# A change to a kernel

A Trainium2 kernel in raw Bass for eight cores. Each change is traced through the code before it is run; then its result is given, and at the end why.

## The inputs

From the reference program:

~~~python
kernel_name = 'mk_prb_d2_jaxref_1024_593dd6'
~~~

The reference program's inputs, by name, type and shape, before any split over the cores:

~~~text
L0_attn_x: float32 [8, 2048, 1024]
L0_attn_conv_w: float32 [1024, 1, 4]
L0_attn_conv_b: float32 [1024]
L0_attn_in_proj_w: float32 [320, 1024]
L0_attn_in_proj_b: float32 [320]
L0_attn_A_log: float32 [64]
L0_attn_out_proj_w: float32 [1024, 64]
L0_attn_out_proj_b: float32 [1024]
L0_ffn_gate_w: float32 [8, 1024]
L0_ffn_gate_bias: float32 [8]
L0_ffn_w1: float32 [8, 1024, 1024]
L0_ffn_w3: float32 [8, 1024, 1024]
L0_ffn_w2: float32 [8, 1024, 1024]
L0_ffn_sw1: float32 [2048, 1024]
L0_ffn_sw3: float32 [2048, 1024]
L0_ffn_sw2: float32 [1024, 2048]
L1_attn_Wq: float32 [1024, 1024]
L1_attn_Wk: float32 [1024, 1024]
L1_attn_Wv: float32 [1024, 1024]
L1_attn_Wo: float32 [1024, 1024]
L1_ffn_router_w: float32 [8, 1024]
L1_ffn_w1: float32 [8, 4096, 1024]
L1_ffn_b1: float32 [8, 4096]
L1_ffn_w2: float32 [8, 1024, 4096]
L1_ffn_b2: float32 [8, 1024]
~~~

## The kernel

This version passes the check below. Parts that the changes do not touch are left out, as marked.

~~~python
import numpy as np
from contextlib import ExitStack
import concourse.bass as bass
import concourse.mybir as mybir
from concourse.bass_utils import run_bass_kernel_spmd
F32 = mybir.dt.float32
BF16 = mybir.dt.bfloat16
I32 = mybir.dt.int32
AF = mybir.ActivationFunctionType
ALU = mybir.AluOpType
AX = mybir.AxisListType
D = 1024
T = 2048
KT = D // 128
NTT = T // 128
CW = 512
NCH = T // CW
# ... lines 18 to 20 left out
NPAIR = D // 128
NBLK = T // 64
F1 = 4 * D
NT = 23
NA = 2 * NT
CHK = 4096
L0ROWS = 6 * 128
# ... lines 28 to 32 left out
def build():
    nc = bass.Bass("TRN2", target_bir_lowering=False)
    def din(name, shape):
        return nc.dram_tensor(name, shape, F32, kind="ExternalInput").ap()
    def scratch(name, shape, dt):
        return nc.dram_tensor(name, shape, dt).ap()
    d_x = din("x", [T, D])
    d_y = nc.dram_tensor("y", [T, D], F32, kind="ExternalOutput").ap()
# ... lines 41 to 49 left out
    d_sh = din("shared", [2 * L0ROWS, CHK])
    d_w0 = din("l0w", [NE * L0ROWS, CHK])
    d_w1 = din("l1w", [NE * L1ROWS, CHK])
# ... lines 53 to 55 left out
    d_wo = din("wo", [128, KT * D])
    d_xn0 = scratch("s_xn0", [T, D], BF16)
    d_xm = scratch("s_xm", [T, D], F32)
    d_y0 = scratch("s_y0", [NT * 256, D], F32)
    d_x1 = scratch("s_x1", [T, D], F32)
    d_xn1 = scratch("s_xn1", [T, D], BF16)
    d_q = scratch("s_q", [D, T], BF16)
    d_k = scratch("s_k", [D, T], BF16)
    d_v = scratch("s_v", [T, D], BF16)
# ... lines 65 to 67 left out
    d_ot = scratch("s_ot", [D, T], BF16)
    with ExitStack() as top:
        et = top.enter_context
        def sem(name):
            return et(nc.semaphore(name))
# ... lines 73 to 77 left out
        def tsb(ctx, name, w, dt=F32, p=128):
            return ctx.enter_context(nc.sbuf_tensor(name, [p, w], dt))
# ... lines 80 to 99 left out
        wA = tsb(top, "wA", 8 * CHK, BF16)
        yb = wA[0:DS + 1, 6 * CHK:6 * CHK + T]
        outpw = wA[0:DS + 1, 6 * CHK + T:6 * CHK + T + D]
        w_row0 = sem("w_row0")
        w_row1 = sem("w_row1")
        tok0 = sem("tok0")
        tok1 = sem("tok1")
# ... lines 107 to 112 stand in the diff
            return g.indirect_dma_start(
                out=dst, out_offset=None, in_=table,
                in_offset=bass.IndirectOffsetOnAxis(ap=idx, axis=0),
                element_offset=off, bounds_check=bound, oob_is_err=False)
        def router_tables(ctx, rt):
# ... lines 118 to 124 left out
            r["tl"] = tsb(ctx, f"{rt}_tl", NE)
# ... lines 126 to 145 left out
        def per_tok1(ts, c0=0, w=NTT):
            return bass.AP(ts, c0, [[w, 128], [1, NTT], [1, 1]])
        def over_tok(ts):
            return bass.AP(ts, 0, [[NE, 128], [0, NTT], [1, NE]])
        def route_dve(v, l, r, n):
# ... lines 151 to 230 left out
                v.tensor_reduce(bass.AP(r["tl"], 0, [[NE, 128], [1, NE], [1, 1]]),
                                bass.AP(r["cnt"], 0, [[NE * NE, 128], [NE, NE], [1, NE]]),
                                axis=AX.X, op=ALU.add)
# ... lines 234 to 258 left out
            if n == 11:
# ... lines 260 to 272 left out
                v.scalar_tensor_tensor(r["sm"][:], r["et"][:], float(L1ROWS if l else L0ROWS), r["sm"][:],
# ... lines 274 to 280 left out
            if 12 <= n < 20:
# ... lines 282 to 284 left out
                for i in range(4):
# ... lines 286 to 288 left out
                    c0 = i * 2 * NA
                    v.tensor_scalar(r["oha"][q % 2][:, c0:c0 + NA], coli[:, 0:NA],
                                    r["abf"][:, j:j + 1], rowi[:, 0:1], ALU.is_equal, ALU.mult)
                    v.tensor_scalar(r["oha"][q % 2][:, c0 + NA:c0 + 2 * NA], coli[:, 0:NA],
# ... lines 293 to 318 left out
        def chunk_copy(g, dst, src, done):
            g.dma_start(out=dst, in_=src).then_inc(done, 16)
        TP = T + 4
# ... lines 322 to 325 left out
        def ln0_stage():
            with ExitStack() as ctx:
# ... lines 328 to 341 left out
                zr = tsb(ctx, "zr", T, F32, DS)
                br = tsb(ctx, "br", T, F32, DS)
                cr = tsb(ctx, "cr", T, F32, DS)
# ... lines 345 to 356 left out
                normed = lsem("n0_normed")
# ... lines 358 to 373 left out
                def _(s):
                    def store(q):
                        s.wait_ge(normed, q + 1)
                        s.dma_start(out=d_xn0[q * 128:(q + 1) * 128, :], in_=xnr[q % 3][:]).then_inc(xn_st[q % 3], 16)
                    for tt in range(NTT):
                        if tt >= 4:
                            s.wait_ge(normed, tt - 3)
# ... lines 381 to 393 left out
                def _(g):
# ... lines 395 to 402 left out
                    def part(ts, w, c0, a):
                        return bass.AP(ts, c0, [[KT * w, 128], [w, KT], [1, a]])
# ... lines 405 to 410 left out
                    g.drain()
                    g.tensor_copy(gwb[:], gw[:])
                    for j in range(DCONV):
                        g.tensor_tensor(bass.AP(gwt, j * KT * 3 * DS, [[DCONV * KT * 3 * DS, 128], [3 * DS, KT], [1, 3 * DS]]),
# ... lines 415 to 420 stand in the diff
                def _(t):
                    def logits(q):
                        t.wait_ge(evicted, q + 1)
                        for k in range(KT):
                            t.matmul(bank(7, 384 + q * NE, 384 + (q + 1) * NE), xcol(k, q * 128, (q + 1) * 128),
                                     gatew[:, k * NE:(k + 1) * NE], start=(k == 0), stop=(k == KT - 1))
                    def project(c):
# ... lines 428 to 438 left out
                        n = CW - 1 if c == NCH - 1 else CW
# ... lines 440 to 451 left out
                    for tt in range(NTT):
                        t.wait_ge(normed, tt + 1)
# ... lines 454 to 464 left out
                    project(NCH - 1)
                @blk.scalar
                def _(s):
# ... lines 468 to 490 left out
                    def soft(c):
                        if c == 0:
                            s.wait_ge(bias_r, 1)
                        if c == NCH - 1:
# ... lines 495 to 511 left out
                    proj_out(NCH - 1)
# ... lines 513 to 518 left out
                def _(v):
# ... lines 520 to 540 left out
                    def norm(tt):
# ... lines 542 to 549 left out
                        v.drain().then_inc(normed, 1)
# ... lines 551 to 585 left out
                    for c in range(NCH):
                        b = c % 2
                        cols = slice(c * CW, (c + 1) * CW)
                        if c == 2:
                            proj_out(3)
                            v.wait_ge(pev_a, NCH)
                            for dst, q in ((zr, 9), (br, 10), (cr, 11)):
                                v.tensor_scalar(dst[:, T - 1:T], sm[:, q:q + 1], -1.0, None, ALU.mult)
                            v.drain().then_inc(last_r, 1)
                        v.wait_ge(pev_a, c + 1)
                        v.tensor_scalar(t2[b][:], zr[:, cols], sm[:, 6:7], 0.0, ALU.add, ALU.max)
# ... lines 597 to 612 left out
                        v.scalar_tensor_tensor(t6[b][:], br[:, cols], sm[:, 7:8], t6[b][:], ALU.add, ALU.mult)
# ... lines 614 to 616 left out
                        v.drain()
                        v.scalar_tensor_tensor(yb[0:DS, cols], cr[:, cols], sm[:, 8:9], hs[b][:], ALU.add, ALU.mult)
                        v.drain().then_inc(state, 1)
        def w_up(w, which, fm, k):
# ... lines 621 to 627 stand in the diff
                  16: 12, 17: 13, 18: 14, 19: 15, 20: 16, 21: 17, 22: 18, 23: 19, 26: 20}
        def shared0_stage(wB, hs, xg):
            with ExitStack() as ctx:
                r = router_tables(ctx, "r0")
# ... lines 632 to 637 left out
                dn_mm = lsem("s0_dn")
                y_fr = lsem("s0_yfr")
# ... lines 640 to 644 left out
                def _(g):
                    last_w = g.to_reg(NE * L0ROWS - 1)
                    last_t = g.to_reg(T - 1)
                    g.wait_ge(w_row0, 1)
                    for j in range(6):
                        gather(g, wB[:, j * CHK:(j + 1) * CHK], d_w0, wrow_i[0][:, 0:1], last_w,
                               j * 128 * CHK).then_inc(wb_ld[j], 16)
# ... lines 652 to 670 left out
                def _(t):
                    g = d = 0
                    for kind, c in SH_ORDER:
                        if kind == "up":
                            for fm in range(KT):
# ... lines 676 to 678 left out
                                if c == 0:
                                    t.wait_ge(wa_ld[fm // 2], 16)
                                for which in range(2):
                                    for k in range(KT):
                                        mm = t.matmul(bank(2 * which + g % 2), w_up(wA, which, fm, k),
# ... lines 684 to 690 left out
                        else:
                            t.wait_ge(hdone, c + 1)
                            for j in (4, 5):
                                t.wait_ge(wa_ld[j], 16)
                            for tl in range(4):
                                for n in range(2):
                                    if d >= 3:
                                        t.wait_ge(y_fr, d - 2)
                                    for fm in range(KT):
                                        t.matmul(bank(4 + d % 3), hs[c % 2][:, fm * CW + tl * 128:fm * CW + (tl + 1) * 128],
                                                 w_dn(wA, fm, n), start=(fm == 0), stop=False)
                                    t.matmul(bank(4 + d % 3), yb[:, c * CW + tl * 128:c * CW + (tl + 1) * 128],
                                             outpw[:, n * CW:(n + 1) * CW], start=False, stop=True).then_inc(dn_mm, 1)
                                    d += 1
                @blk.scalar
                def _(s):
                    s.preload_act_table(AF.Silu)
                    for g in range(KT * NCH):
# ... lines 709 to 717 left out
                def _(v):
                    g = d = 0
                    for kind, c in SH_ORDER:
                        if kind == "up":
                            if c >= 2:
                                v.wait_ge(dn_mm, 8 * (c - 1))
# ... lines 724 to 731 left out
                        else:
                            for tl in range(4):
                                q = 4 * c + tl
                                v.wait_ge(a_ld[q % 3], 16 * (q // 3 + 1))
                                for n in range(2):
                                    v.wait_ge(dn_mm, d + 1)
                                    cols = slice(n * CW, (n + 1) * CW)
                                    v.tensor_add(acc[q % 3][:, cols], acc[q % 3][:, cols], bank(4 + d % 3)).then_inc(y_fr, 1)
                                    d += 1
                                v.drain().then_inc(row, 1)
        def routed0_stage(wB, hs, xg):
            with ExitStack() as ctx:
# ... lines 744 to 750 left out
                dn_mm = lsem("e0_dn")
                y_fr = lsem("e0_yfr")
                turned = lsem("e0_turned")
                xgt_cp = lsem("e0_xgtcp")
                y_st = [lsem(f"e0_yst{i}") for i in range(4)]
                blk = ctx.enter_context(nc.Block("routed0", no_gpsimd_drain=True))
                @blk.gpsimd
                def _(g):
                    last_w = g.to_reg(NE * L0ROWS - 1)
                    last_t = g.to_reg(T - 1)
                    for i in range(1, NT):
                        if i >= 2:
                            g.wait_ge(turned, 2 * (i - 1))
                        for tl in range(2):
                            gather(g, xg[i % 2][tl][:], d_xn0, tok_i[0][:, 2 * i + tl:2 * i + tl + 1],
                                   last_t).then_inc(xg_ld[i % 2], 16)
# ... lines 767 to 784 stand in the diff
                @blk.tensor
                def _(t):
                    def turn(i):
                        t.wait_ge(xg_ld[i % 2], 32 * (i // 2 + 1))
# ... lines 789 to 797 left out
                    for i in range(NT):
                        t.wait_ge(xgt_cp, 2 * (i + 1))
                        for j in range(4):
                            u = 4 * i + j
                            t.wait_ge(wb_ld[j], 16 * (i + 1))
# ... lines 803 to 809 left out
                                                      w_up(wB, which, 2 * j + f, k),
                                                      xgt[i % 2][:, k * 256:(k + 1) * 256],
                                                      start=(k == 0), stop=(k == KT - 1))
                            mm.then_inc(up_mm, 1)
# ... lines 814 to 823 stand in the diff
                                    mm = t.matmul(bank(4 + d % 2), hs[i % 2][:, fm * 256 + tl * 128:fm * 256 + (tl + 1) * 128],
                                                  w_dn(wB, fm, n), start=(fm == 0), stop=(fm == KT - 1))
                                mm.then_inc(dn_mm, 1)
                                d += 1
# ... lines 828 to 846 left out
                def _(v):
                    d = 0
                    for i in range(NT):
                        for j in range(4):
                            u = 4 * i + j
# ... lines 852 to 862 stand in the diff
                                d += 1
        def shared1_stage(wB, hs):
            with ExitStack() as ctx:
                silu = [tsb(ctx, f"s1_silu{i}", CW, BF16) for i in range(2)]
# ... lines 867 to 877 left out
                dn_mm = lsem("s1_dn")
                y_fr = lsem("s1_yfr")
# ... lines 880 to 882 left out
                normed = lsem("s1_normed")
# ... lines 884 to 891 left out
                def _(g):
                    last_y = g.to_reg(NT * 256 - 1)
                    for q in range(NTT):
# ... lines 895 to 898 left out
                        if 1 <= q <= 3:
                            w = KT * D
                            chunk_copy(g, wB[:, (q - 1) * w:q * w], d_wqkv[:, (q - 1) * w:q * w], s_wqkv[q - 1])
                @blk.sync
                def _(s):
                    def store(q):
                        s.wait_ge(var, q + 1)
                        s.dma_start(out=d_x1[q * 128:(q + 1) * 128, :], in_=acc[q % 4][:]).then_inc(a_st[q % 4], 16)
                        s.wait_ge(normed, q + 1)
                        s.dma_start(out=d_xn1[q * 128:(q + 1) * 128, :], in_=xnr[q % 3][:]).then_inc(n_st[q % 3], 16)
                    for q in range(NTT):
                        if q >= 4:
                            s.wait_ge(a_st[q % 4], 16 * (q // 4))
                            s.wait_ge(normed, q - 3)
# ... lines 913 to 922 left out
                def _(t):
# ... lines 924 to 928 left out
                    def turn(q):
                        if q:
                            logits(q - 1)
                        t.wait_ge(normed, q + 1)
# ... lines 933 to 936 left out
                    for kind, c in SH_ORDER:
                        if kind == "up":
                            for fm in range(KT):
# ... lines 940 to 942 left out
                                if c == 0:
                                    t.wait_ge(wa_ld[fm // 2], 32)
                                for which in range(2):
                                    for k in range(KT):
                                        mm = t.matmul(bank(2 * which + g % 2), w_up(wA, which, fm, k),
# ... lines 948 to 950 left out
                        else:
                            t.wait_ge(hdone, c + 1)
                            for j in (4, 5):
                                t.wait_ge(wa_ld[j], 32)
                            for tl in range(4):
                                for n in range(2):
                                    if d >= 2:
                                        t.wait_ge(y_fr, d - 1)
                                    for fm in range(KT):
                                        mm = t.matmul(bank(4 + d % 2), hs[c % 2][:, fm * CW + tl * 128:fm * CW + (tl + 1) * 128],
                                                      w_dn(wA, fm, n), start=(fm == 0), stop=(fm == KT - 1))
                                    mm.then_inc(dn_mm, 1)
# ... lines 963 to 998 left out
                def _(v):
                    def norm(q):
# ... lines 1001 to 1008 left out
                        v.drain().then_inc(normed, 1)
                    g = d = 0
                    for kind, c in SH_ORDER:
                        if kind == "up":
                            if c >= 2:
                                v.wait_ge(dn_mm, 8 * (c - 1))
# ... lines 1015 to 1020 left out
                        else:
                            for q in range(4 * c, 4 * c + 4):
                                a = acc[q % 4]
                                v.wait_ge(a_ld[q % 4], 16 * (q // 4 + 1))
                                for n in range(2):
                                    v.wait_ge(dn_mm, d + 1)
                                    cols = slice(n * CW, (n + 1) * CW)
                                    v.tensor_add(a[:, cols], a[:, cols], bank(4 + d % 2)).then_inc(y_fr, 1)
# ... lines 1029 to 1044 left out
        def qkv_stage(wB):
            with ExitStack() as ctx:
                r = router_tables(ctx, "r1")
                stg = [tsb(ctx, f"qk_stg{i}", T, BF16) for i in range(3)]
# ... lines 1049 to 1053 left out
                NG = 2 * NPAIR + NTT // 2
                W = KT * D
                @blk.gpsimd
                def _(g):
                    last_w = g.to_reg(NE * L1ROWS - 1)
                    g.wait_ge(w_row1, 1)
                    for j in range(8):
                        gather(g, wA[:, j * CHK:(j + 1) * CHK], d_w1, wrow_i[1][:, 0:1], last_w,
                               j * 128 * CHK).then_inc(wa_ld[j], 16)
                    g.wait_ge(tok1, 1)
                @blk.sync
                def _(s):
                    for q in range(NG):
                        s.wait_ge(ev_a, 2 * (q + 1))
                        s.wait_ge(ev_v, 2 * (q + 1))
                        if q < 2 * NPAIR:
                            dst = (d_q, d_k)[q % 2][(q // 2) * 128:(q // 2 + 1) * 128, :]
                            s.dma_start(out=dst, in_=stg[q % 3][:]).then_inc(st[q % 3], 16)
                        else:
                            a = q - 2 * NPAIR
# ... lines 1074 to 1078 left out
                def _(t):
                    for j in range(2):
                        t.wait_ge(s_wqkv[j], 16)
                    for n in range(4 * NG):
# ... lines 1083 to 1085 left out
                        if q == 2 * NPAIR and c == 0:
                            t.wait_ge(s_wqkv[2], 16)
                        for k in range(KT):
                            if q < 2 * NPAIR:
# ... lines 1090 to 1092 left out
                            else:
                                tt = (q - 2 * NPAIR) * 2 + c // 2
# ... lines 1095 to 1103 left out
                def _(s):
                    s.preload_act_table_set("natural_log_exp_and_others")
                    for m in range(2 * NG):
# ... lines 1107 to 1111 left out
                        s.activation(stg[q % 3][:, c * CW:(c + 1) * CW], bank(n % 6), AF.Copy,
                                     scale=0.125 if q < 2 * NPAIR and q % 2 == 0 else 1.0)
# ... lines 1114 to 1117 left out
                def _(v):
                    for m in range(2 * NG):
# ... lines 1120 to 1124 left out
                        v.tensor_scalar(stg[q % 3][:, c * CW:(c + 1) * CW], bank(n % 6),
                                        0.125 if q < 2 * NPAIR and q % 2 == 0 else 1.0, None, ALU.mult)
# ... lines 1127 to 1133 left out
        CHAIN = {1: "c0", 3: "c1", 4: "c2", 6: "c3", 8: "c4"}
        def woven_order():
            stat = [(u, par, qt, h) for u in range(NPAIR) for par in range(2) for qt in range(NTT) for h in range(2)]
            outs = [(u, qc, kt) for u in range(NPAIR) for qc in range(NCH) for kt in range(NTT)]
# ... lines 1138 to 1157 left out
            def experts(limit, end=False):
                nonlocal spent, nx, burst
                while nx < len(units) and (burst or spent < limit):
# ... lines 1161 to 1168 left out
                    elif burst:
# ... lines 1170 to 1172 left out
            for b in range(beats):
# ... lines 1174 to 1180 left out
                if 0 < hd <= 2 * NPAIR:
# ... lines 1182 to 1187 left out
                if j >= 0:
# ... lines 1189 to 1192 left out
                    if len(lag) > 2:
                        p = lag.pop(0)
                        order.append(("pv",) + p)
                        if p[2] == NTT - 1:
                            order.append(("ofin", p[0], p[1]))
                experts(per * (b + 1), True)
            for p in lag:
                order.append(("pv",) + p)
                if p[2] == NTT - 1:
                    order.append(("ofin", p[0], p[1]))
            while nx < len(units):
# ... lines 1204 to 1213 stand in the diff
                NQ = NTT * NBLK
                mx = [tsb(ctx, f"mx{i}", NQ) for i in range(2)]
                sg = [tsb(ctx, f"sg{i}", NQ) for i in range(2)]
                cm = tsb(ctx, "cm", NQ)
# ... lines 1218 to 1237 left out
                q_in = [[sem(f"w_qin{i}{c}") for c in range(NCH)] for i in range(2)]
# ... lines 1239 to 1241 left out
                o_mm = sem("w_omm")
# ... lines 1243 to 1245 left out
                dn_mm = sem("w_dn")
# ... lines 1247 to 1267 left out
                y_st = [sem(f"w_yst{i}") for i in range(2)]
# ... lines 1269 to 1276 left out
                for st in order:
# ... lines 1278 to 1283 left out
                    elif kind in ("U", "D"):
# ... lines 1285 to 1299 left out
                def chunk_rows(vis):
                    return (vis // NT) * 8 * 128 * CHK
                @blk.gpsimd
                def _(g):
                    last_w = g.to_reg(NE * L1ROWS - 1)
                    last_t = g.to_reg(T - 1)
                    last_b = g.to_reg(NE * 128 - 1)
                    def weights(nv, c):
                        gather(g, wA[:, c * CHK:(c + 1) * CHK], d_w1, wrow_i[1][:, nv % NT:nv % NT + 1],
                               last_w, chunk_rows(nv) + c * 128 * CHK).then_inc(wa_ld[c], 16)
# ... lines 1310 to 1317 left out
                    for st in order:
# ... lines 1319 to 1327 left out
                        elif kind == "D" and st[2] % 2 == 1 and st[1] + 1 < NVIS:
                            vis, j = st[1:]
                            g.wait_ge(dn_mm, 8 * vis + j + 1)
                            weights(vis + 1, 4 + j // 2)
                        elif kind == "X" and st[1] + 1 < NT:
                            i = st[1] + 1
# ... lines 1334 to 1339 stand in the diff
                            cols = slice(qc * CW, (qc + 1) * CW)
                            g.memset(QA[0][u % 2][64:128, cols], 0.0)
                            g.memset(QA[1][u % 2][0:64, cols], 0.0)
                            g.drain().then_inc(zeroed, 1)
                @blk.sync
                def _(s):
                    def load_q(u, qc):
                        cols = slice(qc * CW, (qc + 1) * CW)
                        for p in range(2):
                            r0 = 64 * p
                            s.dma_start(out=QA[p][u % 2][r0:r0 + 64, cols],
                                        in_=d_q[u * 128 + r0:u * 128 + r0 + 64, cols]).then_inc(q_in[u % 2][qc], 16)
                    def load_k(u):
                        for p in range(2):
                            r0 = 64 * p
                            s.dma_start(out=KA[p][u % 3][r0:r0 + 64, :],
# ... lines 1356 to 1360 left out
                    for u in range(3):
                        load_k(u)
                        if u < 2:
                            for qc in range(NCH):
                                load_q(u, qc)
                            load_v(u)
                    for st in order:
                        kind = st[0]
                        if kind == "ofin":
# ... lines 1370 to 1372 left out
                            s.dma_start(out=d_ot[u * 128:(u + 1) * 128, qc * CW:(qc + 1) * CW],
                                        in_=ots[n % 2][:]).then_inc(ot_st[n % 2], 16)
                            if u + 2 < NPAIR:
                                s.wait_ge(o_mm, nth[("o", u, qc, NTT - 1)] + 1)
                                load_q(u + 2, qc)
                                if qc == NCH - 1:
                                    if u + 3 < NPAIR:
# ... lines 1380 to 1382 left out
                        elif kind == "D" and st[2] >= 6:
# ... lines 1384 to 1387 left out
                            s.dma_start(out=dst[i * 256 + tl * 128:i * 256 + (tl + 1) * 128, :],
                                        in_=yst[tl][:]).then_inc(y_st[tl], 16)
                            if tl == 1 and NT <= vis + 1 < NVIS:
                                i = vis + 1 - NT
                                for tl in range(2):
                                    s.wait_ge(y_st[tl], 16 * (vis + 1))
                                    s.dma_start(out=yst[tl][:], in_=d_yp[i * 256 + tl * 128:i * 256 + (tl + 1) * 128, :]
                                                ).then_inc(yp_ld[tl], 16)
                        elif kind == "X":
# ... lines 1397 to 1399 left out
                        elif kind == "U" and st[2] == 15 and NT <= st[1] + 2 < NVIS:
# ... lines 1401 to 1407 left out
                    for i in range(2):
                        s.wait_ge(ot_st[i], 16 * 16)
                        s.wait_ge(y_st[i], 16 * NVIS)
                        s.wait_ge(xgt_st[i], 16 * len(range(i, NT, 2)))
                @blk.tensor
                def _(t):
                    t.wait_ge(const, 1)
                    for st in order:
# ... lines 1416 to 1418 left out
                        if kind == "s":
# ... lines 1420 to 1426 left out
                            for c in range(2):
                                k0 = (2 * hh + c) * CW
                                mm = t.matmul(unit(place[st], c * CW, (c + 1) * CW), QA[par][u % 2][:, qt * 128:(qt + 1) * 128],
                                              KA[par][u % 3][:, k0:k0 + CW], start=True, stop=True)
                            mm.then_inc(s_mm, 1)
                        elif kind == "turn":
# ... lines 1433 to 1438 left out
                        elif kind == "o":
# ... lines 1440 to 1443 left out
                            for par in range(2):
                                mm = t.matmul(unit(place[st], par * CW, (par + 1) * CW), KA[par][u % 3][:, kt * 128:(kt + 1) * 128],
                                              QA[par][u % 2][:, qc * CW:(qc + 1) * CW], start=True, stop=True)
                            mm.then_inc(o_mm, 1)
                        elif kind == "pv":
# ... lines 1449 to 1453 left out
                            for par in range(2):
                                c0 = kt * 128 + par * 64
                                mm = t.matmul(bank(4, 0, CW, 64 * par, 64 * par + 64), V[u % 2][:, c0:c0 + 64],
# ... lines 1457 to 1459 left out
                        elif kind == "X":
                            t.wait_ge(xg_in, 32 * (st[1] + 1))
                            for tl in range(2):
                                for k in range(KT):
                                    c0 = tl * 1024 + k * 128
                                    tr = t.transpose(unit16(place[st])[:, c0:c0 + 128], xg[tl][:, k * 128:(k + 1) * 128], ident[:])
                            tr.then_inc(x_mm, 1)
                        elif kind == "U":
# ... lines 1468 to 1473 left out
                            if fm % 4 == 0:
                                t.wait_ge(wa_ld[fm // 4], WBASE[fm // 4] + 16 * (vis + 1))
                            for k in range(KT):
                                w0 = (fm // 4) * CHK + k * 512 + (fm % 4) * 128
                                mm = t.matmul(slot(place[st]), wA[:, w0:w0 + 128],
                                              xgt[vis % 2][:, k * 256:(k + 1) * 256], start=(k == 0), stop=(k == KT - 1))
                            mm.then_inc(up_mm, 1)
                        elif kind == "D":
# ... lines 1482 to 1485 left out
                            if tl == 0:
                                t.wait_ge(wa_ld[4 + n], WBASE[4 + n] + 16 * (vis + 1))
                            for fm in range(16):
                                w0 = (4 + n) * CHK + fm * 256
                                mm = t.matmul(slot(place[st]), h[vis % 2][:, fm * 256 + tl * 128:fm * 256 + (tl + 1) * 128],
                                              wA[:, w0:w0 + 256], start=(fm == 0), stop=(fm == 15))
                            mm.then_inc(dn_mm, 1)
                @blk.scalar
                def _(s):
                    s.preload_act_table_set("natural_log_exp_and_others")
                    for st in order:
# ... lines 1497 to 1503 left out
                        elif kind == "c0":
# ... lines 1505 to 1507 left out
                        elif kind == "c1":
# ... lines 1509 to 1511 left out
                        elif kind == "o":
                            n = nth[st]
                            s.wait_ge(o_mm, n + 1)
# ... lines 1515 to 1517 left out
                        elif kind == "U":
# ... lines 1519 to 1525 left out
                        elif kind == "G":
                            vis = st[1]
                            if vis >= 2:
                                s.wait_ge(dn_mm, 8 * (vis - 1))
# ... lines 1530 to 1535 left out
                def _(v):
# ... lines 1537 to 1551 left out
                    for i in range(3):
                        v.tensor_scalar(KA[0][i][64:128, :], es[0][64:128, :].bitcast(BF16), pm[64:128, 0:1], None, ALU.is_equal)
                        v.tensor_scalar(KA[1][i][0:64, :], es[0][0:64, :].bitcast(BF16), pm[0:64, 0:1], None, ALU.is_equal)
                    v.drain().then_inc(const, 1)
                    def seg(ts, c0, n, step=1):
                        return bass.AP(ts, c0, [[NQ, 128], [NBLK, NTT], [step, n]])
                    for st in order:
                        kind = st[0]
                        if kind == "s":
# ... lines 1561 to 1564 left out
                            c0 = qt * NBLK + hh * 16
                            v.tensor_reduce(bass.AP(m, c0, [[NQ, 128], [1, 16], [1, 1]]),
                                            unit(place[st]).rearrange("p (b k) -> p b k", k=64), axis=AX.X, op=ALU.max)
                            v.drain()
                            v.tensor_reduce(rn[:, n % 4:n % 4 + 1], m[:, qt * NBLK:c0 + 16], axis=AX.X, op=ALU.max,
                                            negate=True).then_inc(rmax, 1)
                        elif kind == "sum":
# ... lines 1572 to 1577 left out
                        elif kind == "c0":
# ... lines 1579 to 1583 left out
                        elif kind == "c1":
# ... lines 1585 to 1589 left out
                        elif kind == "c2":
# ... lines 1591 to 1597 left out
                        elif kind == "c3":
# ... lines 1599 to 1605 left out
                        elif kind == "c4":
# ... lines 1607 to 1614 left out
                        elif kind == "turn":
# ... lines 1616 to 1620 left out
                        elif kind == "ofin":
# ... lines 1622 to 1626 left out
                        elif kind == "X":
# ... lines 1628 to 1636 left out
                        elif kind == "D":
                            vis, j = st[1:]
                            n, tl = divmod(j, 2)
                            cols = slice(n * 256, (n + 1) * 256)
                            if n == 0 and vis >= NT:
                                v.wait_ge(yp_ld[tl], 16 * (vis - NT + 1))
                            elif n == 0 and vis:
                                v.wait_ge(y_st[tl], 16 * vis)
                            v.wait_ge(dn_mm, nth[st] + 1)
                            if vis < NT:
# ... lines 1647 to 1655 stand in the diff
                acc = [tsb(ctx, f"f_acc{i}", D) for i in range(6)]
# ... lines 1657 to 1663 stand in the diff
                y_fr = sem("f_yfr")
                used = sem("f_used")
                a_ld = [sem(f"f_ald{i}") for i in range(6)]
                a_st = [sem(f"f_ast{i}") for i in range(6)]
                g_ld = [sem(f"f_gld{i}") for i in range(4)]
                blk = ctx.enter_context(nc.Block("tail", no_gpsimd_drain=True))
# ... lines 1670 to 1676 stand in the diff
                            g.wait_ge(used, q - 3)
                        gather(g, ya[q % 4][:], d_y1, slot_i[1][:, q:q + 1], last_y).then_inc(g_ld[q % 4], 16)
# ... lines 1679 to 1687 stand in the diff
                            s.dma_start(out=acc[q % 6][:], in_=d_x1[q * 128:(q + 1) * 128, :]).then_inc(a_ld[q % 6], 16)
                        if q >= 4:
                            p = q - 4
                            s.wait_ge(used, p + 1)
# ... lines 1692 to 1694 left out
                @blk.tensor
                def _(t):
                    for q in range(NTT):
                        tr = t.transpose(bank16(6 + q // 8, (q % 8) * 128, (q % 8 + 1) * 128, 0, NE),
# ... lines 1699 to 1713 stand in the diff
                def _(v):
                    v.wait_ge(g_tr, 1)
                    for i in range(2):
                        v.tensor_copy(gt[0:NE, i * 1024:(i + 1) * 1024], bank16(6 + i, 0, 1024, 0, NE))
                    v.drain().then_inc(g_cp, 1)
                    for q in range(NTT):
                        a = acc[q % 6]
                        v.wait_ge(a_ld[q % 6], 16 * (q // 6 + 1))
                        for n in range(2):
                            v.wait_ge(mm_s, 2 * q + n + 1)
                            cols = slice(n * CW, (n + 1) * CW)
                            v.tensor_add(a[:, cols], a[:, cols], bank((2 * q + n) % 6)).then_inc(y_fr, 1)
# ... lines 1726 to 1731 left out
        with ExitStack() as front:
# ... lines 1733 to 1736 left out
            wB = tsb(front, "wB", 6 * CHK, BF16)
            hs = [tsb(front, f"hsh{i}", KT * CW, BF16) for i in range(2)]
            with ExitStack() as rows0:
                xg = [[tsb(rows0, f"e0_xg{i}{j}", D, BF16) for j in range(2)] for i in range(2)]
                xg_ld = [lsem(f"e0_xgld{i}") for i in range(2)]
                shared0_stage(wB, hs, xg)
                routed0_stage(wB, hs, xg)
            shared1_stage(wB, hs)
# ... lines 1745 to 1752 stand in the diff
    P = 128
    def part(w):
        return c(w.reshape(-1, P, w.shape[1]).transpose(1, 0, 2).reshape(P, -1))
    perm = np.concatenate([np.arange(DS),
                           DS + 2 * np.arange(DS), DS + 1 + 2 * np.arange(DS),
                           3 * DS + 2 * np.arange(DS), 3 * DS + 1 + 2 * np.arange(DS)])
    inpw = part(c(i["L0_attn_in_proj_w"][perm].T))
    inpb = c(i["L0_attn_in_proj_b"][perm].reshape(5, DS).T)
    convw = c(i["L0_attn_conv_w"][:, 0, :].reshape(KT, P, DCONV).transpose(1, 0, 2).reshape(P, -1))
    convb = c(i["L0_attn_conv_b"].reshape(KT, P).T)
    alog = c(i["L0_attn_A_log"].reshape(DS, 1))
    outpw = c(np.concatenate([i["L0_attn_out_proj_w"].T, i["L0_attn_out_proj_b"].reshape(1, D)], axis=0))
    gatew = part(c(i["L0_ffn_gate_w"].T))
    gbias = c(np.broadcast_to(i["L0_ffn_gate_bias"][None, :], (P, NE)).astype(np.float32))
    routerw = part(c(i["L1_ffn_router_w"].T))
# ... lines 1768 to 1774 stand in the diff
                                      i["L0_ffn_sw2"][:, s * D:(s + 1) * D]) for s in range(2)]))
    def gelu_half(w1, w2):
        a = w1.reshape(4, 512, KT, P).transpose(0, 3, 2, 1).reshape(4 * P, CHK)
        d = w2.T.reshape(16, P, 4, 256).transpose(2, 1, 0, 3).reshape(4 * P, CHK)
# ... lines 1779 to 1782 left out
    l1b1 = c(i["L1_ffn_b1"].reshape(NE, F1 // P, P).transpose(0, 2, 1).reshape(NE * P, F1 // P))
    wqkv = c(np.concatenate([part(i["L1_attn_Wq"]), part(i["L1_attn_Wk"]), part(i["L1_attn_Wv"])], axis=1))
    return dict(convw=convw, convb=convb, inpw=inpw, inpb=inpb, alog=alog, outpw=outpw, gatew=gatew,
                gbias=gbias, routerw=routerw, shared=shared, l0w=l0w, l1w=l1w, l1b1=l1b1,
                l1b2=c(i["L1_ffn_b2"]), wqkv=wqkv, wo=part(i["L1_attn_Wo"]))
# ... lines 1788 to 1800 left out
~~~

## The check

Each version is built for the chip and then run in the instruction-level simulator with its race detector on. The run must end, and the outputs must be finite and agree with the reference within bounds. A version can fail by a data race, a semaphore race, a deadlock, NaN or inf, wrong values, a read of memory that it has not written, or a refusal by the build. The simulator fills memory that was never written with NaN and refuses most reads of bytes that still belong to an earlier tile. The race detector takes semaphore waits and drains, with what follows from them, as order. Queue order serves between TensorE's matmuls and transposes, except in the row-tile case below; on another engine it does not order a compute instruction's write after an earlier compute instruction's read, whatever the distance. It also counts as data races, when nothing orders them, two engines on one PSUM bank and 32-partition quadrant, reads included; two matmuls from different row tiles of one tiling mode into one bank and quadrant; and two Pool instructions in which different Q7 cores both read or both write the same 16 partitions, the cores being counted from each operand's start partition. A wait on an engine's compute instruction covers its earlier compute instructions. Most reads of SBUF or PSUM bytes last written under another tensor's name are refused, padding included.

## Change 1, to the kernel above

~~~diff
--- before.py
+++ after.py
@@ -107,6 +107,7 @@
         wa_ld = [sem(f"wa_ld{j}") for j in range(8)]
         wb_ld = [sem(f"wb_ld{j}") for j in range(6)]
         s_wqkv = [sem(f"s_wqkv{j}") for j in range(3)]
+        wo_ld = sem("wo_ld")
         s_small = sem("s_small")
         s_cast = sem("s_cast")
         def gather(g, dst, table, idx, bound, off=0):
@@ -415,6 +416,7 @@
                                         part(gw, 3 * DS, 0, 3 * DS),
                                         bass.AP(convw, j, [[KT * DCONV, 128], [DCONV, KT], [0, 3 * DS]]), ALU.mult)
                     g.drain().then_inc(folded, 1)
+                    g.wait_ge(normed, NTT - 4)
                     for j in range(6):
                         chunk_copy(g, wA[:, j * CHK:(j + 1) * CHK], d_sh[j * 128:(j + 1) * 128, :], wa_ld[j])
                 @blk.tensor
@@ -621,7 +623,7 @@
             c0 = (fm // 2) * CHK + which * 2048 + k * 256 + (fm % 2) * 128
             return w[:, c0:c0 + 128]
         def w_dn(w, fm, n):
-            c0 = (4 + fm // 4) * CHK + (fm % 4) * 1024 + n * CW
+            c0 = (4 + n) * CHK + fm * CW
             return w[:, c0:c0 + CW]
         SH_ORDER = [("up", 0), ("up", 1), ("dn", 0), ("up", 2), ("dn", 1), ("up", 3), ("dn", 2), ("dn", 3)]
         PIECE0 = {0: 0, 1: 1, 4: 2, 5: 3, 6: 4, 7: 5, 8: 6, 9: 7, 12: 8, 13: 9, 14: 10, 15: 11,
@@ -767,18 +769,18 @@
                         for j in range(6):
                             if j < 4:
                                 g.wait_ge(up_mm, 4 * (i - 1) + j + 1)
-                            elif j == 4:
-                                g.wait_ge(dn_mm, 4 * i)
+                            else:
+                                g.wait_ge(dn_mm, 4 * (i - 1) + 2 * (j - 4) + 2)
                             gather(g, wB[:, j * CHK:(j + 1) * CHK], d_w0, wrow_i[0][:, i:i + 1], last_w,
                                    j * 128 * CHK).then_inc(wb_ld[j], 16)
-                        if i == 2:
-                            for j in range(6):
-                                chunk_copy(g, wA[:, j * CHK:(j + 1) * CHK], d_sh[L0ROWS + j * 128:L0ROWS + (j + 1) * 128, :],
-                                           wa_ld[j])
+                        if i % 3 == 0 and i < 21:
+                            j = i // 3 - 1
+                            chunk_copy(g, wA[:, j * CHK:(j + 1) * CHK], d_sh[L0ROWS + j * 128:L0ROWS + (j + 1) * 128, :],
+                                       wa_ld[j])
                 @blk.sync
                 def _(s):
                     for q in range(2 * NT):
-                        s.wait_ge(y_fr, 2 * (q + 1))
+                        s.wait_ge(y_fr, 4 * (q // 2) + 3 + q % 2)
                         s.dma_start(out=d_y0[q * 128:(q + 1) * 128, :], in_=yr[q % 4][:]).then_inc(y_st[q % 4], 16)
                     for i in range(4):
                         s.wait_ge(y_st[i], 16 * len(range(i, 2 * NT, 4)))
@@ -814,10 +816,9 @@
                         if i + 1 < NT:
                             turn(i + 1)
                         t.wait_ge(hdone, i + 1)
-                        for j in (4, 5):
-                            t.wait_ge(wb_ld[j], 16 * (i + 1))
-                        for tl in range(2):
-                            for n in range(2):
+                        for n in range(2):
+                            t.wait_ge(wb_ld[4 + n], 16 * (i + 1))
+                            for tl in range(2):
                                 if d >= 2:
                                     t.wait_ge(y_fr, d - 1)
                                 for fm in range(KT):
@@ -852,11 +853,11 @@
                             v.wait_ge(silu_s, u + 1)
                             v.tensor_mul(hs[i % 2][:, j * CW:(j + 1) * CW], silu[u % 2][:], bank(2 + u % 2)).then_inc(hmul, 1)
                         v.drain().then_inc(hdone, 1)
-                        for tl in range(2):
-                            q = 2 * i + tl
-                            if q >= 4:
-                                v.wait_ge(y_st[q % 4], 16 * (q // 4))
-                            for n in range(2):
+                        for n in range(2):
+                            for tl in range(2):
+                                q = 2 * i + tl
+                                if n == 0 and q >= 4:
+                                    v.wait_ge(y_st[q % 4], 16 * (q // 4))
                                 v.wait_ge(dn_mm, d + 1)
                                 v.tensor_copy(yr[q % 4][:, n * CW:(n + 1) * CW], bank(4 + d % 2))
                                 v.drain().then_inc(y_fr, 1)
@@ -1204,10 +1205,9 @@
                 order.append(units[nx])
                 nx += 1
             return order
-        def woven_stage():
+        def woven_stage(KA):
             with ExitStack() as ctx:
                 QA = [[tsb(ctx, f"qa{p}{i}", T, BF16) for i in range(2)] for p in range(2)]
-                KA = [[tsb(ctx, f"ka{p}{i}", T, BF16) for i in range(3)] for p in range(2)]
                 V = [tsb(ctx, f"v{i}", NTT * 128, BF16) for i in range(2)]
                 PT = [tsb(ctx, f"pt{i}", 2 * CW, BF16) for i in range(3)]
                 es = [tsb(ctx, f"es{i}", 2 * CW) for i in range(2)]
@@ -1334,6 +1334,12 @@
                             g.wait_ge(x_mm, i)
                             for tl in range(2):
                                 gather(g, xg[tl][:], d_xn1, tok_i[1][:, 2 * i + tl:2 * i + tl + 1], last_t).then_inc(xg_in, 16)
+                        elif kind == "ofin" and st[1] + 3 >= NPAIR and st[1] + 1 < NPAIR and st[2] == NCH - 1:
+                            u = st[1]
+                            g.wait_ge(o_mm, 64 * (u + 1))
+                            for p in range(2):
+                                i = 2 * (u + 3 - NPAIR) + p
+                                g.dma_start(out=KA[p][u % 3][:], in_=d_wo[:, i * T:(i + 1) * T]).then_inc(wo_ld, 16)
                         elif kind == "ofin" and st[1] + 2 < NPAIR:
                             u, qc = st[1:]
                             g.wait_ge(o_mm, nth[("o", u, qc, NTT - 1)] + 1)
@@ -1647,9 +1653,9 @@
                                 v.tensor_copy(yst[tl][:, cols], slot(place[st])).then_inc(y_ev, 1)
                             else:
                                 v.tensor_add(yst[tl][:, cols], yst[tl][:, cols], slot(place[st])).then_inc(y_ev, 1)
-        def tail_stage():
+        def tail_stage(KA):
             with ExitStack() as ctx:
-                wo = tsb(ctx, "wo_s", KT * D, BF16)
+                wo = [KA[i % 2][(NPAIR - 3 + i // 2) % 3] for i in range(4)]
                 b2 = tsb(ctx, "b2_s", D, BF16, NE)
                 gt = tsb(ctx, "gt", T, BF16, NE)
                 ot = tsb(ctx, "ot", NPAIR * T, BF16)
@@ -1657,7 +1663,7 @@
                 ya = [tsb(ctx, f"f_ya{i}", D) for i in range(4)]
                 yv = [tsb(ctx, f"f_yv{i}", D) for i in range(4)]
                 w_ld = sem("f_wld")
-                o_ld = sem("f_old")
+                o_ld = [sem(f"f_old{c}") for c in range(NCH)]
                 g_tr = sem("f_gtr")
                 g_cp = sem("f_gcp")
                 mm_s = sem("f_mm")
@@ -1670,7 +1676,6 @@
                 @blk.gpsimd
                 def _(g):
                     last_y = g.to_reg(NT * 256 - 1)
-                    g.dma_start(out=wo[:], in_=d_wo).then_inc(w_ld, 16)
                     g.dma_start(out=b2[:], in_=d_b2).then_inc(w_ld, 16)
                     for q in range(NTT):
                         if q >= 4:
@@ -1679,9 +1684,15 @@
                         gather(g, yv[q % 4][:], d_y1, slot_i[1][:, NTT + q:NTT + q + 1], last_y).then_inc(g_ld[q % 4], 16)
                 @blk.sync
                 def _(s):
-                    s.dma_start(out=ot[:].rearrange("p (u t) -> p u t", u=NPAIR),
-                                in_=d_ot.rearrange("(u p) t -> p u t", p=128)).then_inc(o_ld, 16)
+                    def load_o(c):
+                        cols = slice(c * CW, (c + 1) * CW)
+                        s.dma_start(out=ot[:].rearrange("p (u t) -> p u t", u=NPAIR)[:, :, cols],
+                                    in_=d_ot.rearrange("(u p) t -> p u t", p=128)[:, :, cols]).then_inc(o_ld[c], 16)
+                    load_o(0)
                     for q in range(NTT + 4):
+                        if q == 4:
+                            for c in range(1, NCH):
+                                load_o(c)
                         if q < NTT:
                             if q >= 6:
                                 s.wait_ge(a_st[q % 6], 16 * (q // 6))
@@ -1699,15 +1710,17 @@
                                          gdense[:, q * NE:(q + 1) * NE], ident[:])
                     tr.then_inc(g_tr, 1)
                     t.wait_ge(g_cp, 1)
-                    t.wait_ge(w_ld, 32)
-                    t.wait_ge(o_ld, 16)
+                    t.wait_ge(w_ld, 16)
+                    t.wait_ge(wo_ld, 64)
                     for d in range(2 * NTT):
                         q, n = divmod(d, 2)
+                        if d % 8 == 0:
+                            t.wait_ge(o_ld[d // 8], 16)
                         if d >= 6:
                             t.wait_ge(y_fr, d - 5)
                         for u in range(NPAIR):
                             t.matmul(bank(d % 6), ot[:, u * T + q * 128:u * T + (q + 1) * 128],
-                                     wo[:, u * D + n * CW:u * D + (n + 1) * CW], start=(u == 0), stop=False)
+                                     wo[u // 2][:, (u % 2) * D + n * CW:(u % 2) * D + (n + 1) * CW], start=(u == 0), stop=False)
                         t.matmul(bank(d % 6), gt[0:NE, q * 128:(q + 1) * 128], b2[0:NE, n * CW:(n + 1) * CW],
                                  start=False, stop=True).then_inc(mm_s, 1)
                 @blk.vector
@@ -1745,8 +1758,10 @@
             nc.clear_and_free_semaphores(l0_sems)
             nc.all_engine_barrier()
             qkv_stage(wB)
-        woven_stage()
-        tail_stage()
+        with ExitStack() as back:
+            KA = [[tsb(back, f"ka{p}{i}", T, BF16) for i in range(3)] for p in range(2)]
+            woven_stage(KA)
+            tail_stage(KA)
     return nc
 def _prep_weights(i):
     c = np.ascontiguousarray
@@ -1768,7 +1783,7 @@
     def swiglu(w1, w3, w2):
         a = w1.reshape(4, 256, KT, P).transpose(0, 3, 2, 1).reshape(4, P, KT * 256)
         b = w3.reshape(4, 256, KT, P).transpose(0, 3, 2, 1).reshape(4, P, KT * 256)
-        d = w2.T.reshape(2, 4, P, D).transpose(0, 2, 1, 3).reshape(2, P, 4 * D)
+        d = w2.T.reshape(8, P, 2, 512).transpose(2, 1, 0, 3).reshape(2, P, CHK)
         return np.concatenate([np.concatenate([a, b], axis=2), d], axis=0).reshape(6 * P, CHK)
     l0w = c(np.concatenate([swiglu(i["L0_ffn_w1"][e], i["L0_ffn_w3"][e], i["L0_ffn_w2"][e]) for e in range(NE)]))
     shared = c(np.concatenate([swiglu(i["L0_ffn_sw1"][s * D:(s + 1) * D], i["L0_ffn_sw3"][s * D:(s + 1) * D],
~~~

### Trace

1. The diff, in order.
- A top-level semaphore `wo_ld` is added.
- In ln0, the Pool queue gains `g.wait_ge(normed, NTT - 4)` before the six `chunk_copy` loads into `wA`.
- `w_dn` becomes `(4 + n) * CHK + fm * CW`, and `swiglu` on the host repacks `d` to match.
- routed0 on Pool: the waits on `dn_mm` for chunks 4 and 5 are split, and the shared `wA` reloads spread over `i = 3, 6, ..., 18`.
- routed0 on sync, tensor and vector: the down loop runs n outside tl, and the `y_fr` threshold of the store changes.
- `KA` moves from the woven stage to an outer context, `back`.
- The woven Pool queue gains an `elif` on `ofin` that loads `d_wo` into `KA`, placed ahead of the existing `ofin` branch.
- The tail reads `wo` out of four `KA` tensors, splits `o_ld` into four semaphores, and lowers `w_ld` to 16.

2. `g.wait_ge(normed, NTT - 4)`: can Pool stop here while the vector engine needs Pool? `normed` gets one increment per `norm(tt)` and the wait is for 12 of 16. `folded` is signalled just above the new wait, so projections are not held by it. The `wA` chunks are first needed in shared0. No printed line makes the first 12 norms depend on `wa_ld`.

3. Does `w_dn` agree with the host? `w2.T.reshape(8, P, 2, 512)` has axes fm, p, n, col, and the transpose gives n, p, fm, col. Row block n, partition p, column `fm*512 + col` is what `(4 + n) * CHK + fm * CW` reads. At fm=7 the end is 7*512+512 = 4096 = CHK. shared0 and shared1 wait for both chunks 4 and 5, and both call this same function. The layouts agree.

4. routed0 reload of `wB`. For i=1, chunk 4 waits `dn_mm >= 2` and chunk 5 waits `dn_mm >= 4`. The tensor order in visit 0 is (n0,tl0), (n0,tl1), (n1,tl0), (n1,tl1), so two increments end the reads of chunk 4 and four end those of chunk 5. For i=22 the thresholds are 86 and 88, and visit 21 ends at 88. Could the tensor engine starve? It waits `wb_ld[4 + n]` at 16*(i+1), fed by gathers that depend only on visit i-1. The rows for visit i are gathered at the head of iteration i, before the weight waits, so `turn(i + 1)` is served. No cycle appears.

5. The reload of `wA`: i = 3, 6, 9, 12, 15, 18 gives j = 0 to 5, each once, so each `wa_ld` reaches the 32 that shared1 waits for. It is later than the former i == 2, and its destination is not read by any printed routed0 line.

6. Output rows in routed0. Store q waits `4 * (q // 2) + 3 + q % 2`: q=0 gives 3, q=1 gives 4, q=2 gives 7, q=45 gives 92. The y_fr count after (n1, tl) of visit i is 4i+3+tl, so both halves have been copied. At n == 0 the vector engine waits `y_st[q % 4]` for `16 * (q // 4)` before the first half of each row tile; the second half follows in that visit. Banks 4 and 5 alternate by d and the tensor engine waits `y_fr >= d - 1`. This rewrite holds.

7. The new woven branch: `st[1] + 3 >= NPAIR and st[1] + 1 < NPAIR and st[2] == NCH - 1`. NPAIR = 1024 // 128 = 8 and NCH = 4, so it takes `("ofin", 5, 3)` and `("ofin", 6, 3)`. Indices: u=5 gives i = 0, 1 into `KA[p][2]`; u=6 gives i = 2, 3 into `KA[p][0]`. The tail has `wo = [KA[i % 2][(NPAIR - 3 + i // 2) % 3] ...]`: slots 2, 2, 0, 0. They match. Columns `i*T` cover two k-blocks of D = 1024, as `wo[u // 2]` with `(u % 2) * D` reads. Four DMAs give `wo_ld` its 64.

8. Is `KA` free then? `g.wait_ge(o_mm, 64 * (u + 1))`: one `o` step per (u, qc, kt) is 4*16 = 64 per pair, so all `o` reads of pair u have ended. `load_k(u + 3)` is issued only when `u + 3 < NPAIR`, so nothing else is printed as refilling slot 2 after pair 5 or slot 0 after pair 6.

9. What did `("ofin", 5, 3)` do before? The next branch is `elif kind == "ofin" and st[1] + 2 < NPAIR:`. It holds for u = 0 to 5, since 5+2 = 7 < 8. It is an `elif` in the same chain, so at u=5, qc=3 the new branch now wins and the old body is skipped: `g.memset(QA[0][u % 2][64:128, cols], 0.0)`, `g.memset(QA[1][u % 2][0:64, cols], 0.0)` and `g.drain().then_inc(zeroed, 1)`. For u=6 the old branch did not apply, so nothing is lost there.

10. Does anything depend on the lost body? For u=5 the clearing prepares slot `QA[..][1]`, columns 1536 to 2047, for pair 7. Sync still does `load_q(u + 2, qc)` there, since it tests `u + 2 < NPAIR`, but `load_q` fills only `QA[p]` rows `64*p` to `64*p+63`. The other 64 rows face the block pattern written once by `KA[0][i][64:128, :]` and `KA[1][i][0:64, :]`, and the statistics matmul `s` contracts over all 128 partitions, so these rows must be clean first.

11. Who waits on `zeroed`? The waiting line is among those left out, so its exact form cannot be quoted. The printed increments show the count: this branch formerly gave 6*4 = 24 and now gives 23. A signal raised once per (u, qc) is meant for a per-chunk consumer, and a wait for the last chunk of pair 7 would need the full count. No later `ofin` on Pool adds another increment: u=6 and u=7 do not meet the old test. Such a consumer, the `s` step or whatever writes those rows, would never be released. Its later `o_mm`, then `ofin`, and the closing waits on `ot_st` would stop behind it.

12. If that wait did not cover the last chunk, pair 7 would compute row statistics for query tiles 12 to 15 with the contents left from pair 5, a wrong-value or ordering fault. The missing increment makes the hang the likelier form.

13. The tail. `load_o(c)` keeps partition dim 0 and slices the free dims; d % 8 == 0 waits `o_ld[d // 8]` at d = 0, 8, 16, 24, which is q = 0, 4, 8, 12, the chunk starts. Sync issues chunks 1 to 3 at q == 4 behind waits from earlier `q` only; the `used` and `a_ld` steps of q < 4 need chunk 0. `w_ld` has only b2 left, hence 16. `KA` carries 24 KiB where `wo_s` took 16 KiB; the total cannot be formed.

14. Weighing: steps 2 to 8 and 13 hold on the printed lines. The certain defect is the stolen `("ofin", 5, 3)`, whose `zeroed` increment and two memsets vanish. The forecast is a deadlock in the woven stage, near pair 7's last query chunk, with wrong values as the lesser alternative.

Verdict before the run: it deadlocks (chance of passing: 4 in 100).

### Result

The version deadlocked.

~~~text
DeadlockException: Deadlock detected!
simulate(): machine quiescent with 5 timeline(s) still parked — deadlock:
  Core 0: PE is stuck at I-28785 (EventSemaphore, just before kernel.py:1435): w_zeroed (Sem138) is 23 and must be >= 24. Everything found on this core that adds to it has run; PL I-13046 (Drain, just before kernel.py:114) is the last in program order.
  Core 0: DVE is stuck at I-41567 (EventSemaphore, just before kernel.py:1572): w_smm (Sem152) is 472 and must be >= 473. PE I-28787 (Matmult, kernel.py:1435) would add 1, but comes 2 instructions after I-28785, where PE is stuck; 39 more instructions would add to it.
  Core 0: PL is stuck at I-13084 (EventSemaphore, just before kernel.py:114): w_up (Sem162) is 585 and must be >= 588. PE I-28799 (Matmult, kernel.py:1484) would add 1, but comes 14 instructions after I-28785, where PE is stuck; 150 more instructions would add to it.
  Core 0: ACT is stuck at I-36633 (EventSemaphore, just before kernel.py:1509): w_rmax (Sem165) is 472 and must be >= 473. DVE I-41570 (TensorReduce, kernel.py:1575) would add 1, but comes 3 instructions after I-41567, where DVE is stuck; 39 more instructions would add to it.
  Core 0: SP is stuck at I-13694 (EventSemaphore, just before kernel.py:1379): w_otr (Sem175) is 24 and must be >= 25. DVE I-41603 (TensorCopy, kernel.py:1632) would add 1, but comes 36 instructions after I-41567, where DVE is stuck; 7 more instructions would add to it.
~~~

## Trying a fix

Steps 9 to 11 found this fault: `w_zeroed` stands at 23 where PE must see 24, the increment lost at `("ofin", 5, 3)`. The parked waits on `w_smm`, `w_rmax`, `w_up` and `w_otr` all follow from PE. Both bodies must run there, so the load becomes its own `if` behind the chain.

~~~diff
--- before.py
+++ after.py
@@ -1335,10 +1335,4 @@
                             for tl in range(2):
                                 gather(g, xg[tl][:], d_xn1, tok_i[1][:, 2 * i + tl:2 * i + tl + 1], last_t).then_inc(xg_in, 16)
-                        elif kind == "ofin" and st[1] + 3 >= NPAIR and st[1] + 1 < NPAIR and st[2] == NCH - 1:
-                            u = st[1]
-                            g.wait_ge(o_mm, 64 * (u + 1))
-                            for p in range(2):
-                                i = 2 * (u + 3 - NPAIR) + p
-                                g.dma_start(out=KA[p][u % 3][:], in_=d_wo[:, i * T:(i + 1) * T]).then_inc(wo_ld, 16)
                         elif kind == "ofin" and st[1] + 2 < NPAIR:
                             u, qc = st[1:]
@@ -1348,4 +1342,10 @@
                             g.memset(QA[1][u % 2][0:64, cols], 0.0)
                             g.drain().then_inc(zeroed, 1)
+                        if kind == "ofin" and st[1] + 3 >= NPAIR and st[1] + 1 < NPAIR and st[2] == NCH - 1:
+                            u = st[1]
+                            g.wait_ge(o_mm, 64 * (u + 1))
+                            for p in range(2):
+                                i = 2 * (u + 3 - NPAIR) + p
+                                g.dma_start(out=KA[p][u % 3][:], in_=d_wo[:, i * T:(i + 1) * T]).then_inc(wo_ld, 16)
                 @blk.sync
                 def _(s):
~~~

Pool again clears `QA` for all six pairs, so `zeroed` reaches 24, and both `d_wo` loads still run, bringing `wo_ld` to 64. At u=5 the added `o_mm` wait asks for 384, which the clearing has already awaited. No space or semaphore is added. The remaining risk is the tail, which the deadlock hid: its reads of `KA`, the split `o_ld` and the counts look consistent on the printed lines. Chance of passing: 91 in 100.

The patched version passed the check.

The pass confirms that no second fault lay behind the deadlock in the simulator; the patched version was not run on a chip. The patch cures the fault: at ("ofin", 5, 3) Pool runs the clearing and then the two `d_wo` loads, and nothing of the change is given up. The forecast's equality of the two `o_mm` waits assumes that `nth` numbers the `o` steps in order, which left-out lines set. No other printed chain needs mending.

## Why change 1 failed

A wait above the sum of all increments never ends; the rule comes from the code and the message. Before the change the old test stood as the only printed `ofin` branch in this Pool chain, so no other printed condition could take a step from it. The Trainium skill's page on hangs lists unsatisfiable semaphore waits as a cause, so a chip would hang too (not run).

The trace in hindsight. Step 9 decided it, and step 11 gave the count that the message confirms. The waiting line was left out, so step 11 inferred the consumer; the message places it on PE, two instructions before one that adds to `w_smm`, which settles that doubt. Step 12's stale statistics did not occur, because the wait covers the last chunk; the patched version runs the memsets. One false detail in step 13: "behind waits from earlier `q` only"; the printed lines for q = 0 to 3 hold no wait, as the tests are `q >= 6` and `q >= 4`.

To carry over. When a branch is inserted ahead of an `elif` on the same step kind, list the steps for which both tests hold, and recount the semaphore increments that the later branch loses against the waits.
